# A change to a kernel

A Trainium2 kernel in raw Bass. Each change is traced through the code before it is run; then its result is given, and at the end why.

## The inputs

From the reference program:

~~~python
kernel_name = 'mk_gps_d1_gnn_r8_370fe0'
~~~

The reference program's inputs, by name, type and shape:

~~~text
x: float32 [6250, 256]
src: int32 [106250]
dst: int32 [106250]
L0_gnn_W1: float32 [256, 512]
L0_gnn_attn_l1: float32 [8, 64]
L0_gnn_attn_r1: float32 [8, 64]
L0_gnn_W2: float32 [512, 256]
L0_gnn_attn_l2: float32 [1, 256]
L0_gnn_attn_r2: float32 [1, 256]
L0_mix_Wq: float32 [256, 256]
L0_mix_Wkv: float32 [512, 256]
L0_mix_Wproj: float32 [256, 256]
L0_mix_bproj: float32 [256]
L0_ffn_Wr: float32 [256, 8]
L0_ffn_br: float32 [8]
L0_ffn_W1: float32 [8, 256, 256]
L0_ffn_b1: float32 [8, 256]
L0_ffn_g1: float32 [8, 256]
L0_ffn_be1: float32 [8, 256]
L0_ffn_m1: float32 [8, 256]
L0_ffn_v1: float32 [8, 256]
L0_ffn_W2: float32 [8, 256, 256]
L0_ffn_b2: float32 [8, 256]
L0_ffn_g2: float32 [8, 256]
L0_ffn_be2: float32 [8, 256]
L0_ffn_m2: float32 [8, 256]
L0_ffn_v2: float32 [8, 256]
L0_ffn_Wo: float32 [8, 256, 256]
L0_ffn_bo: float32 [8, 256]
~~~

## The kernel

This version passes the check below. Parts that the changes do not touch are left out, as marked.

~~~python
import concourse.bass as bass
from concourse import mybir
from contextlib import ExitStack
F32 = mybir.dt.float32
BF16 = mybir.dt.bfloat16
I32 = mybir.dt.int32
ALU = mybir.AluOpType
ACT = mybir.ActivationFunctionType
AX = mybir.AxisListType
P = 128
NODES = 6250
D = 256
NB = 49
NP = NB * P
EDGES = 106250
G = 17
# ... lines 17 to 25 left out
GB = 7
GN = GB * P // 2
assert P * T >= EDGES and NP >= NODES and NB % GB == 0
class Layer:
    def __init__(self, name, heads, width, act_heads):
        self.name, self.heads, self.width = name, heads, width
        self.dim = width // heads
        self.table = width + 8
        self.row = width + 2 * heads
        self.den = width
        self.max = width + heads
        self.act_heads = act_heads
L1 = Layer("l1", 8, 512, 5)
L2 = Layer("l2", 1, 256, 1)
def wait(eng, sem, value):
    if not isinstance(value, int) or value > 0:
        eng.wait_ge(sem, value)
def sweep(eng, body, first=None):
    body(0, 0, 0)
    body(1, 1, 0)
    with eng.Fori(1, NB // 2, 1) as t:
        body(t * 2, 0, t)
        body(t * 2 + 1, 1, t)
    body(NB - 1, 0, NB // 2)
# ... lines 50 to 55 stand in the diff
        self.passed = passed
    def __call__(self, ins):
        ins.then_inc(self.sem, 1)
        self.n += 1
        return ins
    def done(self):
        self.eng.wait_ge(self.sem, self.base + self.n)
    def block(self, n, per):
        self.base, self.n, self.per = n * per, 0, per
    def end(self):
        assert self.n == self.per, (self.n, self.per)
def broad(ap, n):
    return ap.unsqueeze(len(ap.shape)).to_broadcast([*ap.shape, n])
class Scope:
    def __init__(self, nc, tag):
        self.nc, self.tag, self.stack, self.held = nc, tag, ExitStack(), []
# ... lines 72 to 80 left out
    def sb(self, name, shape, dt=F32):
        return self.stack.enter_context(self.nc.sbuf_tensor(f"{self.tag}_{name}", shape, dt))
    def ps(self, name, shape, dt=F32):
        return self.stack.enter_context(self.nc.psum_tensor(f"{self.tag}_{name}", shape, dt))
    def sem(self, name):
        self.held.append(self.nc.alloc_semaphore(f"{self.tag}_{name}"))
        return self.held[-1]
    def sems(self, name, n=2):
        return [self.sem(f"{name}{i}") for i in range(n)]
    def block(self):
        return self.stack.enter_context(self.nc.Block())
def node_pass(nc, a, k):
    with Scope(nc, "na") as s:
# ... lines 94 to 103 left out
        lo_i = s.sb("lo_i", [P, T], I32)
        hi = s.sb("hi", [P, T])
# ... lines 106 to 112 stand in the diff
        sd = s.sb("sd", [P, NB])
        rstd = s.sb("rstd", [P, NB])
        xn = s.sb("xn", [P, 2, D])
        xt = s.sb("xt", [P, 2, 2, P])
        frow = s.sb("frow", [P, 2, L1.table])
# ... lines 118 to 122 left out
        qexp = s.sb("qexp", [P, 2, D])
# ... lines 124 to 126 left out
        p_q = s.ps("p_q", [P, 512])
# ... lines 128 to 130 left out
        loaded, edges_in = s.sem("loaded"), s.sem("edges_in")
        iota_made, step = s.sem("iota_made"), s.sem("step")
        const_ready, wlr_ready = s.sem("const_ready"), s.sem("wlr_ready")
        x_in = s.sems("x_in", GB)
        passed, mv_ready, rstd_ready = s.sem("passed"), s.sem("mv_ready"), s.sem("rstd_ready")
        xn_ready, t_ready, xt_ready = s.sem("xn_ready"), s.sem("t_ready"), s.sem("xt_ready")
        proj_ready, q_ready = s.sem("proj_ready"), s.sem("q_ready")
        row_copied, row_out = s.sem("row_copied"), s.sems("row_out")
        kmin_ready, kexp_ready, kv_ready = s.sem("kmin_ready"), s.sem("kexp_ready"), s.sem("kv_ready")
        qmin_ready, qexp_ready, q_kept = s.sem("qmin_ready"), s.sem("qexp_ready"), s.sem("q_kept")
# ... lines 141 to 143 left out
        block = s.block()
        @block.sync
        def _(sp):
            for i in range(GB):
                n = i * GB
                sp.dma_start(x[:, n:n + GB, :], a["x"][n * P:(n + GB) * P, :].rearrange("(n p) d -> p n d", p=P)
                             ).then_inc(x_in[i], 16)
            sp.dma_start(k.dst[:, :], a["dst"]).then_inc(edges_in, 16)
            sp.dma_start(k.src[:, :], a["src"]).then_inc(edges_in, 16)
            sp.dma_start(w1[:, :, :], a["w1"].rearrange("(k p) n -> p k n", p=P)).then_inc(loaded, 16)
            sp.dma_start(wkv[:, :, :], a["wkv"].rearrange("(k p) n -> p k n", p=P)).then_inc(loaded, 16)
            sp.dma_start(wq[:, :, :], a["wq"].rearrange("(k p) n -> p k n", p=P)).then_inc(loaded, 16)
            sp.dma_start(alr[:, 0, :], a["al1"].to_broadcast([P, 512])).then_inc(loaded, 16)
            sp.dma_start(alr[:, 1, :], a["ar1"].to_broadcast([P, 512])).then_inc(loaded, 16)
            sp.wait_ge(blanked, 1)
            starts = a["starts"].rearrange("(p c t) h -> p c (t h)", p=P, c=GB)
# ... lines 160 to 165 stand in the diff
            nc.gpsimd.iota(iop_i[:, :], [[0, 1]], base=0, channel_multiplier=1).then_inc(iota_made, 1)
            nc.gpsimd.memset(blank[:, :], 0.0).then_inc(blanked, 1)
        @block.vector
        def _(dve):
            c = Steps(dve, step, passed)
# ... lines 171 to 183 left out
            dve.wait_ge(loaded, 5 * 16)
# ... lines 185 to 206 left out
            def norm(n, b):
                wait(dve, t_ready, n - 1)
                nc.vector.tensor_scalar(xn[:, b, :], x[:, bass.ds(n, 1), :].rearrange("p a d -> p (a d)"),
                                        mv[:, bass.ds(n, 1), 0:1].rearrange("p a d -> p (a d)"),
                                        rstd[:, bass.ds(n, 1)], ALU.subtract, ALU.mult).then_inc(xn_ready, 1)
            norm(0, 0)
            def vec(n, b, use):
# ... lines 214 to 228 left out
                nc.vector.tensor_scalar(qmin[:, b, :], p_q[:, 0:D], 0.0, None, ALU.min).then_inc(qmin_ready, 1)
                nc.vector.tensor_copy(vext[:, b, :, 0:P], p_kv[b][:, D:2 * D].rearrange("p (m v) -> p m v", m=2))
                wait(dve, row_out[b], use * 16)
                nc.vector.tensor_copy(frow[:, b, 512:520], p_q[:, D:D + 8])
                nc.vector.tensor_copy(k.er[:, bass.ds(n, 1), :].rearrange("p a h -> p (a h)"),
                                      p_q[:, D + 8:D + 16]).then_inc(lr_copied, 1)
                dve.wait_ge(kexp_ready, n + 1)
# ... lines 236 to 244 stand in the diff
            c(nc.vector.memset(k.cbd[:, :, :], 0.0))
            c(nc.vector.memset(k.kbd[:, :, :], 0.0))
            c.done()
            for m in range(2):
                at = m * (P + 1)
                for h in range(P // MH):
                    r = slice(h * MH, (h + 1) * MH)
                    nc.vector.tensor_copy(k.cbd[r, m, r], p_c[r, at + h * MH:at + (h + 1) * MH])
                    c(nc.vector.tensor_copy(k.kbd[r, m, r], p_c[r, at + P:at + P + 1].to_broadcast([MH, MH])))
# ... lines 254 to 256 left out
        def _(act):
            act.wait_ge(mv_ready, 1)
            nc.scalar.activation(sd[:, :], rstd[:, :], ACT.Sqrt).then_inc(rstd_ready, 1)
            def sca(n, b, use):
                act.wait_ge(t_ready, n + 1)
                wait(act, proj_ready, n - 1)
                nc.scalar.copy(xt[:, b, :, :], p_t[b][:, 0:D].rearrange("p (m v) -> p m v", m=2)).then_inc(xt_ready, 1)
                act.wait_ge(kmin_ready, n + 1)
                nc.scalar.activation(kexp[:, b, :], kmin[:, b, :], ACT.Exp).then_inc(kexp_ready, 1)
                act.wait_ge(qmin_ready, n + 1)
                nc.scalar.activation(qexp[:, b, :], qmin[:, b, :], ACT.Exp).then_inc(qexp_ready, 1)
                wait(act, row_out[b], use * 16)
                nc.scalar.copy(frow[:, b, 0:512], p_f[b][:, :]).then_inc(row_copied, 1)
                act.wait_ge(row_copied, n + 1)
                act.wait_ge(lr_copied, n + 1)
                act.dma_start(a["table1"][bass.ds(n * P, P), :], frow[:, b, :]).then_inc(row_out[b], 16)
# ... lines 273 to 278 left out
        def _(pe):
# ... lines 280 to 285 left out
            def products(n, b):
# ... lines 287 to 318 left out
            pe.wait_ge(loaded, 5 * 16)
            nc.tensor.matmul(p_acc[:, 0:CW + P], zero[:, 0:P], zero[:, :], start=True, stop=False, skip_group_check=True)
            transposes(0, 0)
            def mat(n, b, use):
                if not (isinstance(n, int) and n == NB - 1):
                    transposes(n + 1, 1 - b)
                products(n, b)
                count(n, b)
                if not (isinstance(n, int) and n == 0):
                    context(n - 1, 1 - b)
            sweep(pe, mat)
# ... lines 330 to 332 left out
def scatter_starts(nc, a, k, pool, done):
    for n in range(NB):
        nc.gpsimd.indirect_dma_start(
# ... lines 336 to 345 stand in the diff
        ones = s.sb("ones", [P, P])
        below = s.sb("below", [NB, NB])
        cum = s.sb("cum", [NB, P])
        lead = s.sb("lead", [NB, 1])
        place = s.sb("place", [NB, 3, P])
# ... lines 351 to 385 stand in the diff
            scatter_starts(nc, a, k, pool, scattered)
        @block.vector
        def _(dve):
            c = Steps(dve, step)
            nc.vector.memset(nxt[:, :], -1).then_inc(nxt_set, 1)
# ... lines 391 to 393 left out
            c(nc.vector.tensor_tensor_scan(cum[:, :], ones[0:NB, :], k.hist[:, :], 0.0, ALU.mult, ALU.add))
# ... lines 395 to 400 left out
            nc.vector.tensor_scalar(own_row[:, :], k.ident[:, :], own[:, 0:1], None, ALU.mult).then_inc(sum_asked, 1)
            dve.wait_ge(nxt_in, 16)
# ... lines 403 to 430 left out
            c(nc.vector.tensor_tensor(cross[:, :], cross[:, :], k.has[:, :], ALU.mult))
            c(nc.vector.tensor_scalar(strip[:, 0, :], strip[:, 0, :], -float(P), None, ALU.add))
            c.done()
# ... lines 434 to 457 stand in the diff
            nc.tensor.matmul(p_s[:, 0:P], ones[:, :], own_row[:, :], start=True, stop=True)
            nc.tensor.matmul(p_s[0:NB, P:P + 1], below[:, :], cum[:, P - 1:P], start=True, stop=True).then_inc(summed, 1)
            pe.wait_ge(turn_asked, 1)
# ... lines 461 to 484 stand in the diff
    table, er_table, sums, tails = a["table" + i_], a["er" + i_], a["sums" + i_], a["tails" + i_]
    G1 = G + 1
    with Scope(nc, "e" + i_) as s:
# ... lines 488 to 490 left out
        rows = s.sb("rows", [P, 2, G, L.table])
# ... lines 492 to 509 left out
        sc = s.sb("sc", [P, 2, H])
# ... lines 511 to 514 left out
        p_t = s.ps("p_t", [P, 512])
        p_d = s.ps("p_d", [P, 512])
        er_in, er0_in, step, er_ready = s.sem("er_in"), s.sem("er0_in"), s.sem("step"), s.sem("er_ready")
        idx_ready, rows_in = s.sem("idx_ready"), s.sems("rows_in")
        passed, passed_sp, d_ready, wr_ready = s.sem("passed"), s.sem("passed_sp"), s.sem("d_ready"), s.sem("wr_ready")
        scaled, summed = s.sem("scaled"), s.sem("summed")
        dm_ready, den_ready = s.sems("dm_ready"), s.sem("den_ready")
        stored = s.sems("stored")
        max_asked, max_spread = s.sem("max_asked"), s.sem("max_spread")
# ... lines 524 to 540 stand in the diff
            sp.wait_ge(tail_out, 32)
            sp.wait_ge(stored[0], 16 * NB)
            sp.wait_ge(stored[1], 16 * NB)
        @block.gpsimd
        def _(pool):
            nc.gpsimd.indirect_dma_start(out=er0[:, :], out_offset=None, in_=er_table,
                                         in_offset=bass.IndirectOffsetOnAxis(ap=k.dst[:, 0:1], axis=0)).then_inc(er0_in, 16)
            def gather(n, b, use):
                wait(pool, summed, (n - 1) * G)
                nc.gpsimd.sem_inc(passed)
                nc.gpsimd.tensor_copy(idx[:, b, :], k.src[:, bass.ds(n * G, G)]).then_inc(idx_ready, 1)
                pool.wait_ge(idx_ready, n + 1)
                nc.gpsimd.sem_inc(passed)
                for g in range(G):
                    nc.gpsimd.indirect_dma_start(out=rows[:, b, g, :], out_offset=None, in_=table,
                                                 in_offset=bass.IndirectOffsetOnAxis(ap=idx[:, b, g:g + 1], axis=0)
                                                 ).then_inc(rows_in[b], 16)
            sweep(pool, gather)
        @block.vector
        def _(dve):
# ... lines 561 to 582 left out
            def batch(n, b, use):
# ... lines 584 to 604 left out
                nc.vector.tensor_tensor(d[:, :, 1:G1], eext[:, :, 1:G1], mext[:, b, :, 1:G1], ALU.subtract).then_inc(d_ready, 1)
# ... lines 606 to 609 left out
                wait(dve, stored[0], n * 16)
# ... lines 611 to 619 left out
                c(nc.vector.tensor_tensor(wr[:, b, :, 0:1], wr[:, b, :, 0:1], dext[:, 1 - b, :, G:G1], ALU.mult))
                dve.wait_ge(scaled, n * G + 1)
                nc.vector.tensor_tensor(ring[:, 0, 0, 0:W], ring[:, 0, 0, 0:W], rows[:, b, 0, 0:W], ALU.add).then_inc(summed, 1)
                c.done()
                nc.vector.tensor_tensor_scan(dext[:, b, :, :].rearrange(flat), kext[:, :, :].rearrange(flat),
                                             wr[:, b, :, :].rearrange(flat), 0.0, ALU.mult, ALU.add).then_inc(den_ready, 1)
                for i, (c0, c1) in enumerate(HALVES):
# ... lines 627 to 632 stand in the diff
                        nc.vector.scalar_tensor_tensor(ring[:, i, j - c0, 0:W], prev, kext[:, 0, j + 1:j + 2],
                                                       rows[:, b, j, 0:W], ALU.mult, ALU.add).then_inc(summed, 1)
                c.end()
            sweep(dve, batch)
            c.base, c.n = NB * per + start, 0
# ... lines 638 to 640 left out
            c(nc.vector.tensor_scalar(om[:, :], k.open[:, :], -1.0, BIG, ALU.add, ALU.mult))
# ... lines 642 to 654 left out
            nc.vector.tensor_tensor(sc[:, 0, :], mm[:, :], gm[:, :], ALU.subtract).then_inc(exp_asked, 1)
# ... lines 656 to 664 left out
            nc.vector.tensor_copy(tl[:, L.max:R], gm[:, :]).then_inc(tail_ready, 1)
        @block.scalar
        def _(act):
            def weights(n, b, use):
                act.wait_ge(d_ready, n + 1)
                wait(act, summed, (n - 1) * G)
                nc.scalar.activation(wr[:, b, :, :].rearrange("p h j -> p (h j)"),
                                     d[:, :, :].rearrange("p h j -> p (h j)"), ACT.Exp).then_inc(wr_ready, 1)
                act.wait_ge(wr_ready, n + 1)
                for i, (c0, c1) in enumerate(HALVES):
                    for j in range(c0, c1):
                        for h in range(AH):
                            at = slice(h * dim, (h + 1) * dim)
# ... lines 678 to 681 left out
                    wait(act, stored[i], n * 16)
                    nc.scalar.copy(ring[:, i, 0:c1 - c0, W:W + H], dext[:, b, :, 1 + c0:1 + c1].rearrange("p h j -> p j h"))
                    nc.scalar.copy(ring[:, i, 0:c1 - c0, L.max:R],
                                   mext[:, b, :, 1 + c0:1 + c1].rearrange("p h j -> p j h")).then_inc(dm_ready[i], 1)
            act.wait_ge(er_ready, 1)
            sweep(act, weights)
            act.wait_ge(exp_asked, 1)
# ... lines 689 to 694 stand in the diff
                last = nc.tensor.matmul(p_m[i][:, 0:w], ones[:, :], diag[:, 4 * i:min(4 * i + 4, H), :].rearrange("p h v -> p (h v)"),
# ... lines 696 to 700 left out
def join_maxima(nc, c, L, rows, m, d):
    c(nc.vector.tensor_tensor(m, rows[:, 0, L.max:L.row], rows[:, 1, L.max:L.row], ALU.max))
    c.done()
    return nc.vector.tensor_tensor(d, rows[:, :, L.max:L.row], m.unsqueeze(1).to_broadcast([P, 2, L.heads]), ALU.subtract)
JOIN_STEPS = 7
def join_sums(nc, c, L, rows, s, q, rec, has, out):
    H, W = L.heads, L.width
# ... lines 708 to 717 left out
    for i in range(2):
        v = rows[:, i, 0:W].rearrange("p (h e) -> p h e", h=H)
        c(nc.vector.tensor_tensor(v, v, broad(q[:, i, :], L.dim), ALU.mult))
    c.done()
    return nc.vector.tensor_tensor(out, rows[:, 0, 0:W], rows[:, 1, 0:W], ALU.add)
def hidden_pass(nc, a, k):
    L = L1
    with Scope(nc, "hi") as s:
        w2 = s.sb("w2", [P, 4, D])
# ... lines 727 to 738 stand in the diff
        ex = s.sb("ex", [P, 2, 512])
        hid = s.sb("hid", [P, 2, 512])
        ht = s.sb("ht", [P, 2, 4, P])
        frow = s.sb("frow", [P, 2, L2.table])
# ... lines 743 to 749 stand in the diff
        scattered, step1, step2 = s.sem("scattered"), s.sem("step1"), s.sem("step2")
        block = s.block()
        @block.sync
        def _(sp):
            sp.dma_start(w2[:, :, :], a["w2"].rearrange("(k p) n -> p k n", p=P)).then_inc(loaded, 16)
            sp.dma_start(alr[:, 0, :], a["al2"].to_broadcast([P, D])).then_inc(loaded, 16)
            sp.dma_start(alr[:, 1, :], a["ar2"].to_broadcast([P, D])).then_inc(loaded, 16)
        def scatter(pool, n):
            pool.wait_ge(er_kept, n + 1)
            nc.gpsimd.indirect_dma_start(
                out=a["starts"], out_offset=bass.IndirectOffsetOnAxis(ap=k.first[:, n:n + 1], axis=0),
                in_=k.er[:, n, :], in_offset=None, bounds_check=P * T - 1, oob_is_err=False).then_inc(scattered, 16)
# ... lines 762 to 769 stand in the diff
                                                 ).then_inc(rows_in[b], 16)
                if n >= 4:
                    scatter(pool, n - 4)
            for n in range(NB - 4, NB):
                scatter(pool, n)
            pool.wait_ge(scattered, 16 * NB)
        @block.vector
        def _(dve):
            c, c1, c2 = Steps(dve, step), Steps(dve, step1), Steps(dve, step2)
            c(nc.vector.memset(wlr[:, :, :], 0.0))
            c.done()
            dve.wait_ge(loaded, 48)
            for lr in range(2):
                c(nc.vector.tensor_tensor(prod[:, :, :], w2[:, :, :], alr[:, lr:lr + 1, :].to_broadcast([P, 4, D]), ALU.mult))
                c.done()
# ... lines 785 to 822 stand in the diff
                nc.scalar.copy(ht[:, b, :, :].rearrange("p k v -> p (k v)"), p_t[b][:, :]).then_inc(ht_ready, 1)
                act.wait_ge(f_ready, n + 1)
                wait(act, row_out[b], use * 16)
                nc.scalar.copy(frow[:, b, :], p_f[b][:, 0:L2.table]).then_inc(row_copied, 1)
                nc.scalar.copy(k.er[:, bass.ds(n, 1), :].rearrange("p a h -> p (a h)"),
# ... lines 828 to 845 stand in the diff
            act.wait_ge(er_out, 16)
            act.wait_ge(row_out[0], 16 * (NB // 2 + 1))
            act.wait_ge(row_out[1], 16 * (NB // 2))
        @block.tensor
        def _(pe):
            pe.wait_ge(loaded, 48)
            pe.wait_ge(wlr_ready, 1)
            def mat(n, b, use):
                pe.wait_ge(hid_ready, n + 1)
                wait(pe, ht_ready, n - 1)
                for kt in range(4):
                    last = nc.tensor.transpose(p_t[b][:, kt * P:(kt + 1) * P], hid[:, b, kt * P:(kt + 1) * P], k.ident[:, :])
                last.then_inc(t_ready, 1)
                pe.wait_ge(ht_ready, n + 1)
                wait(pe, er_kept, n - 1)
                for kt in range(4):
                    nc.tensor.matmul(p_f[b][:, 0:D], ht[:, b, kt, :], w2[:, kt, :], start=kt == 0, stop=kt == 3)
                for kt in range(4):
                    last = nc.tensor.matmul(p_f[b][:, D:D + 16], ht[:, b, kt, :], wlr[:, kt, :], start=kt == 0, stop=kt == 3)
                last.then_inc(f_ready, 1)
            sweep(pe, mat)
def final_pass(nc, a, k):
    L = L2
    GR = NB // GB
    FILLS = 9 * 4
    with Scope(nc, "fi") as s:
# ... lines 872 to 878 left out
        rows = s.sb("rows", [P, GB, 2, L.row])
        m = s.sb("m", [P, GB, 1])
        d = s.sb("d", [P, GB, 2, 1])
        sc = s.sb("sc", [P, GB, 2, 1])
        q = s.sb("q", [P, GB, 2, 1])
        rec = s.sb("rec", [P, GB, 1])
        agg = s.sb("agg", [P, GB, D])
        res = s.sb("res", [P, GB, D])
# ... lines 887 to 904 left out
        p_t = [s.ps(f"p_t{i}", [P, 512]) for i in range(2)]
        loaded, bn_in, step, bn_ready = s.sem("loaded"), s.sem("bn_in"), s.sem("step"), s.sem("bn_ready")
        sd_asked, sd_done, passed = s.sem("sd_asked"), s.sem("sd_done"), s.sem("passed")
        rows_in, res_in, joined = s.sems("rows_in", GB), s.sem("res_in"), s.sem("joined")
        d_ready, sc_ready, x_ready = s.sem("d_ready"), s.sem("sc_ready"), s.sem("x_ready")
        xn_ready, t_ready, xt_ready = s.sem("xn_ready"), s.sem("t_ready"), s.sem("xt_ready")
        gate_ready, lg_ready, lge_ready = s.sem("gate_ready"), s.sem("lg_ready"), s.sem("lge_ready")
        w_ready, wt_turned, wt_ready = s.sem("w_ready"), s.sem("wt_turned"), s.sem("wt_ready")
# ... lines 913 to 926 stand in the diff
                sp.dma_start(res[:, :, :], a["res"][bass.ds(g * (GB * P), GB * P), :].rearrange("(n p) d -> p n d", p=P)
                             ).then_inc(res_in, 16)
            def first():
                load(0, 0, 0)
                for i, name in enumerate(("b1", "g1", "be1", "m1", "v1", "b2", "g2", "be2", "m2", "v2")):
                    sp.dma_start(bn[:, i, :], a[name].rearrange("p e k -> p (e k)")).then_inc(bn_in, 16)
                for i, name in enumerate(("f1", "f2", "fo")):
                    sp.dma_start(wf[i][:, :, :, :], a[name].rearrange("e (k p) n -> p e k n", p=P)).then_inc(loaded, 16)
                sp.dma_start(wr[:, :, :], a["wr"].rearrange("(k p) n -> p k n", p=P)).then_inc(loaded, 16)
                sp.dma_start(br[:, :], a["br"].to_broadcast([P, E])).then_inc(loaded, 16)
                sp.dma_start(bo[:, :], a["bo"]).then_inc(loaded, 16)
            def main(g, b, use, more):
                if more:
                    wait_apart(sp, nc.sync, x_ready, g + 1, passed)
                    load(g + 1, 1 - b, use + b)
                wait_apart(sp, nc.sync, y_added, (g + 1) * FILLS, passed)
                sp.dma_start(a["out"][bass.ds(g * (GB * P), GB * P), :].rearrange("(n p) d -> p n d", p=P),
                             y[:, b, :, :]).then_inc(y_out[b], 16)
            groups(sp, first, main)
            sp.wait_ge(y_out[0], 16 * (GR // 2 + 1))
            sp.wait_ge(y_out[1], 16 * (GR // 2))
# ... lines 948 to 956 left out
        def _(dve):
# ... lines 958 to 978 left out
            def maxima(g):
                for i in range(GB):
                    dve.wait_ge(rows_in[i], g * 32 + 32)
                    join_maxima(nc, c, L, rows[:, i, :, :], m[:, i, :], d[:, i, :, :]).then_inc(d_ready, 1)
            def sums(g, b, use, blocks):
# ... lines 984 to 1044 left out
            def first():
                prepare(0)
                maxima(0)
                sums(0, 0, 0, range(GB))
                spread(0)
                norm(0, 0)
                gate_logits(0)
                gate_weights(0, 0)
                assert c.n == PER, c.n
            def main(g, b, use, more):
# ... lines 1055 to 1072 left out
        def _(act):
# ... lines 1074 to 1076 left out
            def exponents(g):
                for i in range(GB):
                    act.wait_ge(d_ready, g * GB + (i + 1))
                    wait(act, joined, g * GB + (i + 1 - GB))
                    nc.scalar.activation(sc[:, i, :, :], d[:, i, :, :], ACT.Exp).then_inc(sc_ready, 1)
# ... lines 1082 to 1106 left out
            def first():
                exponents(0)
                root(0)
                turned(0, 0)
                gates(0)
                weights(0, 0)
            def main(g, b, use, more):
# ... lines 1114 to 1130 left out
        def _(pe):
# ... lines 1132 to 1183 left out
            def first():
                transposes(0, 0)
                gate(0, 0)
                turn_weights(0, 0)
            def main(g, b, use, more):
                outputs(g, b, -1)
                layer(g, b, 0, 0)
                for e in range(E):
                    layer(g, b, e, 1)
                    if more and e == 6:
                        transposes(g + 1, 1 - b)
                    if more and e == 7:
                        gate(g + 1, 1 - b)
                    if e < E - 1:
                        layer(g, b, e + 1, 0)
                    outputs(g, b, e)
                if more:
                    turn_weights(g + 1, 1 - b)
            groups(pe, first, main)
def gps_kernel(nc, a):
    with Scope(nc, "k") as k:
# ... lines 1205 to 1213 left out
        k.first = k.sb("first", [P, NB], I32)
        k.last = k.sb("last", [P, NB], I32)
        k.tail = k.sb("tail", [P, NB], I32)
# ... lines 1217 to 1235 stand in the diff
def kernel(**inputs):
    import numpy as np
# ... lines 1238 to 1270 left out
~~~

## The check

Each version is built for the chip and then run in the instruction-level simulator with its race detector on. The run must end, and the outputs must be finite and agree with the reference within bounds. A version can fail by a data race, a semaphore race, a deadlock, NaN or inf, wrong values, a read of memory that it has not written, or a refusal by the build. The simulator fills memory that was never written with NaN and refuses most reads of bytes that still belong to an earlier tile.

## Change 1, to the kernel above

~~~diff
--- before.py
+++ after.py
@@ -50,6 +50,15 @@
 def wait_apart(eng, own, sem, value, passed):
     eng.wait_ge(sem, value)
     own.sem_inc(passed)
+def groups(eng, first, main):
+    last = NB // GB - 1
+    first()
+    main(0, 0, 0, True)
+    with eng.Fori(0, (last - 2) // 2, 1) as t:
+        main(t * 2 + 1, 1, t, True)
+        main(t * 2 + 2, 0, t + 1, True)
+    main(last - 1, 1, (last - 1) // 2, True)
+    main(last, 0, last // 2, False)
 class Steps:
     def __init__(self, eng, sem, passed=None):
         self.eng, self.sem, self.base, self.n = eng, sem, 0, 0
@@ -106,7 +115,9 @@
         lo = s.sb("lo", [P, T])
         oneh = s.sb("oneh", [P, 2, G, NB], BF16)
         onel = s.sb("onel", [P, 2, G, P], BF16)
-        x = k.x
+        x = s.sb("x", [P, NB, D])
+        qt = s.sb("qt", [P, 2, D])
+        q_out, passed_sp = s.sems("q_out"), s.sem("passed_sp")
         blank = s.sb("blank", [P, T // GB * 8])
         stats = s.sb("stats", [P, NB, 6])
         mv = s.sb("mv", [P, NB, 2])
@@ -160,6 +171,12 @@
             for i in range(GB):
                 sp.dma_start(starts[:, i, :], blank[:, :]).then_inc(blank_out, 16)
             sp.wait_ge(blank_out, 16 * GB)
+            def keep_queries(n, b, use):
+                wait_apart(sp, nc.sync, q_kept, n + 1, passed_sp)
+                sp.dma_start(a["qt"][bass.ds(n * P, P), :], qt[:, b, :]).then_inc(q_out[b], 16)
+            sweep(sp, keep_queries)
+            sp.wait_ge(q_out[0], 16 * (NB // 2 + 1))
+            sp.wait_ge(q_out[1], 16 * (NB // 2))
         @block.gpsimd
         def _(pool):
             nc.gpsimd.iota(io_i[:, :], [[1, P]], base=0, channel_multiplier=0).then_inc(iota_made, 1)
@@ -236,9 +253,9 @@
                 nc.vector.scalar_tensor_tensor(kphi[:, b, :], p_kv[b][:, 0:D], 0.0, kexp[:, b, :],
                                                ALU.max, ALU.add).then_inc(kv_ready, 1)
                 dve.wait_ge(qexp_ready, n + 1)
+                wait(dve, q_out[b], use * 16)
                 nc.vector.scalar_tensor_tensor(
-                    k.qt[:, :, bass.ds(n * P, P)], p_q[:, 0:D].rearrange("p (m v) -> p m v", m=2), 0.0,
-                    qexp[:, b, :].rearrange("p (m v) -> p m v", m=2), ALU.max, ALU.add).then_inc(q_kept, 1)
+                    qt[:, b, :], p_q[:, 0:D], 0.0, qexp[:, b, :], ALU.max, ALU.add).then_inc(q_kept, 1)
             sweep(dve, vec)
             dve.wait_ge(acc_ready, 1)
             c.base, c.n = start, 0
@@ -336,10 +353,8 @@
             out=a["starts"], out_offset=bass.IndirectOffsetOnAxis(ap=k.first[:, n:n + 1], axis=0),
             in_=k.er[:, n, :], in_offset=None, bounds_check=P * T - 1, oob_is_err=False).then_inc(done, 16)
     pool.wait_ge(done, 16 * NB)
-def attention_pass(nc, a, k):
+def index_pass(nc, a, k):
     with Scope(nc, "at") as s:
-        wproj = s.sb("wproj", [P, 2, D])
-        bproj = s.sb("bproj", [P, D])
         nxt = s.sb("nxt", [P, 1], I32)
         own = s.sb("own", [P, 1])
         own_row = s.sb("own_row", [P, P])
@@ -351,35 +366,18 @@
         pl = s.sb("pl", [P, 3, NB])
         strip = s.sb("strip", [P, 2, NB])
         cross = s.sb("cross", [P, NB])
-        xb = s.sb("xb", [P, 2, D])
-        dmax = s.sb("dmax", [P, 2, D])
-        drec = s.sb("drec", [P, 2, D])
-        att = s.sb("att", [P, 2, 2, P])
-        res = s.sb("res", [P, 2, D])
-        p_ad = [s.ps(f"p_ad{i}", [P, 512]) for i in range(2)]
-        p_o = [s.ps(f"p_o{i}", [P, 512]) for i in range(2)]
         p_s = s.ps("p_s", [P, 512])
         p_r = s.ps("p_r", [P, 512])
-        loaded, step, nxt_in, nxt_set = s.sem("loaded"), s.sem("step"), s.sem("nxt_in"), s.sem("nxt_set")
+        step, nxt_in, nxt_set = s.sem("step"), s.sem("nxt_in"), s.sem("nxt_set")
         sum_asked, summed = s.sem("sum_asked"), s.sem("summed")
         turn_asked, turned = s.sem("turn_asked"), s.sem("turned")
         index_ready, scattered = s.sem("index_ready"), s.sem("scattered")
-        ad_ready, att_ready, o_ready = s.sem("ad_ready"), s.sem("att_ready"), s.sem("o_ready")
-        xb_ready, res_ready, res_out, passed = s.sem("xb_ready"), s.sem("res_ready"), s.sems("res_out"), s.sem("passed")
         block = s.block()
         @block.sync
         def _(sp):
             sp.wait_ge(nxt_set, 1)
             sp.dma_start(nxt[0:P - 1, :], a["dst"][1:P, 0:1],
                          allow_slow_non_contiguous=True).then_inc(nxt_in, 16)
-            sp.dma_start(wproj[:, :, :], a["wproj"].rearrange("(k p) n -> p k n", p=P)).then_inc(loaded, 16)
-            sp.dma_start(bproj[:, :], a["bproj"].to_broadcast([P, D])).then_inc(loaded, 16)
-            def store(n, b, use):
-                wait_apart(sp, nc.sync, res_ready, n + 1, passed)
-                sp.dma_start(a["res"][bass.ds(n * P, P), :], res[:, b, :]).then_inc(res_out[b], 16)
-            sweep(sp, store)
-            sp.wait_ge(res_out[0], 16 * (NB // 2 + 1))
-            sp.wait_ge(res_out[1], 16 * (NB // 2))
         @block.gpsimd
         def _(pool):
             pool.wait_ge(index_ready, 1)
@@ -434,24 +432,6 @@
             c(nc.vector.tensor_tensor(strip[:, 0, :], strip[:, 0, :], cross[:, :], ALU.mult))
             c.done()
             nc.vector.tensor_scalar(k.tail[:, :], strip[:, 0, :], float(P), None, ALU.add).then_inc(index_ready, 1)
-            start = c.n
-            dve.wait_ge(loaded, 32)
-            def vec(n, b, use):
-                c.base, c.n = n * 3 + start, 0
-                dve.wait_ge(ad_ready, n + 1)
-                c(nc.vector.tensor_scalar(dmax[:, b, :], p_ad[b][:, D:2 * D], 1e-6, None, ALU.max))
-                c(nc.vector.tensor_tensor(xb[:, b, :], k.x[:, bass.ds(n, 1), :].rearrange("p a d -> p (a d)"),
-                                          bproj[:, :], ALU.add))
-                c.done()
-                c(nc.vector.reciprocal(drec[:, b, :], dmax[:, b, :]))
-                c.done()
-                wait(dve, o_ready, n - 1)
-                nc.vector.tensor_tensor(att[:, b, :, :].rearrange("p m v -> p (m v)"), p_ad[b][:, 0:D], drec[:, b, :],
-                                        ALU.mult).then_inc(att_ready, 1)
-                dve.wait_ge(o_ready, n + 1)
-                wait(dve, res_out[b], use * 16)
-                nc.vector.tensor_tensor(res[:, b, :], p_o[b][:, 0:D], xb[:, b, :], ALU.add).then_inc(res_ready, 1)
-            sweep(dve, vec)
         @block.tensor
         def _(pe):
             pe.wait_ge(sum_asked, 1)
@@ -461,24 +441,76 @@
             for i in range(3):
                 last = nc.tensor.transpose(p_r[:, i * NB:(i + 1) * NB], place[:, i, :], k.ident[0:NB, 0:NB])
             last.then_inc(turned, 1)
-            pe.wait_ge(loaded, 32)
-            def sums(n, b):
-                wait(pe, att_ready, n - 1)
-                for m in range(2):
-                    q = k.qt[:, m:m + 1, bass.ds(n * P, P)].rearrange("p a v -> p (a v)")
-                    nc.tensor.matmul(p_ad[b][:, m * P:(m + 1) * P], k.cbd[:, m, :], q, start=True, stop=True)
-                    last = nc.tensor.matmul(p_ad[b][:, D + m * P:D + (m + 1) * P], k.kbd[:, m, :], q, start=True, stop=True)
-                last.then_inc(ad_ready, 1)
-            sums(0, 0)
-            def mat(n, b, use):
-                if not (isinstance(n, int) and n == NB - 1):
-                    sums(n + 1, 1 - b)
-                pe.wait_ge(att_ready, n + 1)
-                wait(pe, res_ready, n - 1)
-                for m in range(2):
-                    last = nc.tensor.matmul(p_o[b][:, 0:D], att[:, b, m, :], wproj[:, m, :], start=m == 0, stop=m == 1)
-                last.then_inc(o_ready, 1)
-            sweep(pe, mat)
+class Attention:
+    def __init__(self, nc, a, k, s):
+        self.nc, self.a, self.k = nc, a, k
+        self.wproj = s.sb("wproj", [P, 2, D])
+        self.bproj = s.sb("bproj", [P, D])
+        self.q = s.sb("q", [P, 2, D])
+        self.x = s.sb("x", [P, 2, D])
+        self.xb = s.sb("xb", [P, 2, D])
+        self.dmax = s.sb("dmax", [P, 2, D])
+        self.att = s.sb("att", [P, 2, 2, P])
+        self.res = s.sb("res", [P, 2, D])
+        self.p_ad = [s.ps(f"p_ad{i}", [P, 512]) for i in range(2)]
+        self.p_o = [s.ps(f"p_o{i}", [P, 512]) for i in range(2)]
+        self.loaded, self.step, self.passed = s.sem("mix_loaded"), s.sem("mix_step"), s.sem("mix_passed")
+        self.q_in, self.x_in, self.res_out = s.sems("q_in"), s.sems("x_in"), s.sems("res_out")
+        self.ad_ready, self.att_ready, self.o_ready = s.sem("ad_ready"), s.sem("att_ready"), s.sem("o_ready")
+        self.res_ready, self.x_added = s.sem("res_ready"), s.sem("x_added")
+    def load_weights(self, sp):
+        a = self.a
+        sp.dma_start(self.wproj[:, :, :], a["wproj"].rearrange("(k p) n -> p k n", p=P)).then_inc(self.loaded, 16)
+        sp.dma_start(self.bproj[:, :], a["bproj"].to_broadcast([P, D])).then_inc(self.loaded, 16)
+    def load(self, sp, n, b):
+        at = bass.ds(n * P, P)
+        if not isinstance(n, int) or n >= 2:
+            wait_apart(sp, self.nc.sync, self.ad_ready, n - 1, self.passed)
+            wait_apart(sp, self.nc.sync, self.res_ready, n - 1, self.passed)
+        sp.dma_start(self.q[:, b, :], self.a["qt"][at, :]).then_inc(self.q_in[b], 16)
+        sp.dma_start(self.x[:, b, :], self.a["x"][at, :]).then_inc(self.x_in[b], 16)
+    def store(self, sp, n, b):
+        wait_apart(sp, self.nc.sync, self.res_ready, n + 1, self.passed)
+        sp.dma_start(self.a["res"][bass.ds(n * P, P), :], self.res[:, b, :]).then_inc(self.res_out[b], 16)
+    def stored(self, sp):
+        sp.wait_ge(self.res_out[0], 16 * (NB // 2 + 1))
+        sp.wait_ge(self.res_out[1], 16 * (NB // 2))
+    def quotient(self, dve, n, b, use):
+        nc, c = self.nc, Steps(dve, self.step)
+        c.base = n * 2
+        dve.wait_ge(self.ad_ready, n + 1)
+        c(nc.vector.tensor_scalar(self.dmax[:, b, :], self.p_ad[b][:, D:2 * D], 1e-6, None, ALU.max))
+        c.done()
+        c(nc.vector.reciprocal(self.dmax[:, b, :], self.dmax[:, b, :]))
+        c.done()
+        nc.vector.tensor_tensor(self.att[:, b, :, :].rearrange("p m v -> p (m v)"), self.p_ad[b][:, 0:D],
+                                self.dmax[:, b, :], ALU.mult).then_inc(self.att_ready, 1)
+    def residual(self, dve, n, b, use):
+        nc = self.nc
+        if isinstance(n, int) and n == 0:
+            dve.wait_ge(self.loaded, 32)
+        dve.wait_ge(self.o_ready, n + 1)
+        dve.wait_ge(self.x_in[b], use * 16 + 16)
+        wait(dve, self.res_out[b], use * 16)
+        nc.vector.tensor_tensor(self.xb[:, b, :], self.p_o[b][:, 0:D], self.x[:, b, :], ALU.add).then_inc(self.x_added, 1)
+        dve.wait_ge(self.x_added, n + 1)
+        nc.vector.tensor_tensor(self.res[:, b, :], self.xb[:, b, :], self.bproj[:, :], ALU.add).then_inc(self.res_ready, 1)
+    def products(self, pe, n, b, use):
+        nc, k = self.nc, self.k
+        if isinstance(n, int) and n == 0:
+            pe.wait_ge(self.loaded, 32)
+        pe.wait_ge(self.q_in[b], use * 16 + 16)
+        wait(pe, self.att_ready, n - 1)
+        for m in range(2):
+            q = self.q[:, b, m * P:(m + 1) * P]
+            nc.tensor.matmul(self.p_ad[b][:, m * P:(m + 1) * P], k.cbd[:, m, :], q, start=True, stop=True)
+            last = nc.tensor.matmul(self.p_ad[b][:, D + m * P:D + (m + 1) * P], k.kbd[:, m, :], q, start=True, stop=True)
+        last.then_inc(self.ad_ready, 1)
+        pe.wait_ge(self.att_ready, n + 1)
+        wait(pe, self.res_ready, n - 1)
+        for m in range(2):
+            last = nc.tensor.matmul(self.p_o[b][:, 0:D], self.att[:, b, m, :], self.wproj[:, m, :], start=m == 0, stop=m == 1)
+        last.then_inc(self.o_ready, 1)
 def edge_pass(nc, a, k, L):
     H, W, R, dim, AH = L.heads, L.width, L.row, L.dim, L.act_heads
     i_ = L.name[1]
@@ -524,17 +556,27 @@
         exp_asked, exp_done = s.sem("exp_asked"), s.sem("exp_done")
         tail_asked, tail_summed = s.sem("tail_asked"), s.sem("tail_summed")
         tail_ready, tail_out = s.sem("tail_ready"), s.sem("tail_out")
+        mix = Attention(nc, a, k, s) if L is L2 else None
         block = s.block()
         @block.sync
         def _(sp):
             sp.dma_start(er[:, :, :], a["starts"].rearrange("(p t) h -> p t h", p=P)).then_inc(er_in, 16)
             out = sums.rearrange("(p t) r -> p t r", p=P)
+            if mix:
+                mix.load_weights(sp)
+                mix.load(sp, 0, 0)
             def store(n, b, use):
+                if mix and not (isinstance(n, int) and n == NB - 1):
+                    mix.load(sp, n + 1, 1 - b)
                 for i, (c0, c1) in enumerate(HALVES):
                     wait_apart(sp, nc.sync, summed, n * G + c1, passed_sp)
                     wait_apart(sp, nc.sync, dm_ready[i], n + 1, passed_sp)
                     sp.dma_start(out[:, bass.ds(n * G + c0, c1 - c0), :], ring[:, i, 0:c1 - c0, :]).then_inc(stored[i], 16)
+                if mix:
+                    mix.store(sp, n, b)
             sweep(sp, store)
+            if mix:
+                mix.stored(sp)
             sp.wait_ge(tail_ready, 1)
             sp.dma_start(tails[0:P, :], tl[:, :]).then_inc(tail_out, 16)
             sp.dma_start(tails[P:P + 1, :], none[:, :]).then_inc(tail_out, 16)
@@ -627,6 +669,10 @@
                     if i == 1:
                         wait(dve, stored[1], n * 16)
                     for j in range(max(c0, 1), c1):
+                        if mix and j == 3:
+                            mix.quotient(dve, n, b, use)
+                        if mix and j == 12:
+                            mix.residual(dve, n, b, use)
                         prev = ring[:, i, j - c0 - 1, 0:W] if j > c0 else ring[:, 1 - i, LENGTH[1 - i] - 1, 0:W]
                         dve.wait_ge(scaled, n * G + (j + 1))
                         dve.wait_ge(summed, n * G + j)
@@ -689,6 +735,8 @@
             nc.scalar.activation(sc[:, 1, :], sc[:, 0, :], ACT.Exp).then_inc(exp_done, 1)
         @block.tensor
         def _(pe):
+            if mix:
+                sweep(pe, lambda n, b, use: mix.products(pe, n, b, use))
             pe.wait_ge(max_asked, 1)
             for i in range((H + 3) // 4):
                 w = min(4, H) * P
@@ -727,12 +775,12 @@
         alr = s.sb("alr", [P, 2, D])
         prod = s.sb("prod", [P, 4, D])
         wlr = s.sb("wlr", [P, 4, 16])
-        rows = s.sb("rows", [P, 2, 2, L.row])
-        m = s.sb("m", [P, 2, 8])
-        d = s.sb("d", [P, 2, 2, 8])
-        sc = s.sb("sc", [P, 2, 2, 8])
-        q = s.sb("q", [P, 2, 2, 8])
-        rec = s.sb("rec", [P, 2, 8])
+        rows = s.sb("rows", [P, 2 * GB, 2, L.row])
+        m = s.sb("m", [P, GB, 8])
+        d = s.sb("d", [P, GB, 2, 8])
+        sc = s.sb("sc", [P, 2, GB, 2, 8])
+        q = s.sb("q", [P, 2, GB, 2, 8])
+        rec = s.sb("rec", [P, GB, 8])
         agg = s.sb("agg", [P, 2, 512])
         pos = s.sb("pos", [P, 2, 512])
         neg = s.sb("neg", [P, 2, 512])
@@ -743,7 +791,7 @@
         p_t = [s.ps(f"p_t{i}", [P, 512]) for i in range(2)]
         p_f = [s.ps(f"p_f{i}", [P, 512]) for i in range(2)]
         loaded, step, wlr_ready = s.sem("loaded"), s.sem("step"), s.sem("wlr_ready")
-        rows_in, d_ready, sc_ready = s.sems("rows_in"), s.sem("d_ready"), s.sem("sc_ready")
+        rows_in, d_ready, sc_ready = s.sems("rows_in", 2 * GB), s.sem("d_ready"), s.sem("sc_ready")
         agg_ready, neg_ready, pos_ready, ex_ready = s.sem("agg_ready"), s.sem("neg_ready"), s.sem("pos_ready"), s.sem("ex_ready")
         hid_ready, t_ready, ht_ready, f_ready = s.sem("hid_ready"), s.sem("t_ready"), s.sem("ht_ready"), s.sem("f_ready")
         er_kept, row_copied, row_out, er_out = s.sem("er_kept"), s.sem("row_copied"), s.sems("row_out"), s.sem("er_out")
@@ -762,8 +810,8 @@
         @block.gpsimd
         def _(pool):
             for n in range(NB):
-                b = n % 2
-                wait(pool, agg_ready, n - 1)
+                b = n % (2 * GB)
+                wait(pool, agg_ready, n - 2 * GB + 1)
                 for i, (at, src) in enumerate([(k.last, a["sums1"]), (k.tail, a["tails1"])]):
                     nc.gpsimd.indirect_dma_start(out=rows[:, b, i, :], out_offset=None, in_=src,
                                                  in_offset=bass.IndirectOffsetOnAxis(ap=at[:, n:n + 1], axis=0)
@@ -785,38 +833,62 @@
                 last = c(nc.vector.tensor_reduce(wlr[:, :, 8 * lr:8 * lr + 1], prod[:, :, :], AX.X, ALU.add))
                 c.done()
             nc.vector.memset(prod[:, 0, 0:1], 0.0).then_inc(wlr_ready, 1)
-            def maxima(n, b, use):
-                c1.base, c1.n = n, 0
-                dve.wait_ge(rows_in[b], use * 32 + 32)
-                wait(dve, sc_ready, n - 1)
-                join_maxima(nc, c1, L, rows[:, b, :, :], m[:, b, :], d[:, b, :, :]).then_inc(d_ready, 1)
+            def shares(g, gb):
+                c1.block(g, 6)
+                at = rows[:, gb * GB:(gb + 1) * GB, :, :]
+                for i in range(GB):
+                    if not isinstance(g, int):
+                        dve.wait_ge(rows_in[gb * GB + i], (g - gb) * 16 + 32)
+                    else:
+                        dve.wait_ge(rows_in[gb * GB + i], g // 2 * 32 + 32)
+                c1(nc.vector.tensor_tensor(m[:, :, :], at[:, :, 0, L.max:L.row], at[:, :, 1, L.max:L.row], ALU.max))
+                c1.done()
+                wait(dve, sc_ready, g)
+                nc.vector.tensor_tensor(d[:, :, :, :], at[:, :, :, L.max:L.row],
+                                        m[:, :, :].unsqueeze(2).to_broadcast([P, GB, 2, 8]), ALU.subtract).then_inc(d_ready, 1)
+                dve.wait_ge(sc_ready, g + 1)
+                c1(nc.vector.tensor_tensor(q[:, gb, :, :, :], at[:, :, :, L.den:L.max], sc[:, gb, :, :, :], ALU.mult))
+                c1.done()
+                c1(nc.vector.tensor_tensor(rec[:, :, :], q[:, gb, :, 0, :], q[:, gb, :, 1, :], ALU.add))
+                c1.done()
+                c1(nc.vector.reciprocal(rec[:, :, :], rec[:, :, :]))
+                c1.done()
+                c1(nc.vector.tensor_tensor(rec[:, :, :], rec[:, :, :], broad(k.has[:, bass.ds(g * GB, GB)], 8), ALU.mult))
+                c1.done()
+                c1(nc.vector.tensor_tensor(q[:, gb, :, :, :], sc[:, gb, :, :, :],
+                                           rec[:, :, :].unsqueeze(2).to_broadcast([P, GB, 2, 8]), ALU.mult))
+                c1.done()
+                c1.end()
             def elu(n, b):
                 dve.wait_ge(ex_ready, n + 1)
                 wait(dve, t_ready, n - 1)
                 nc.vector.scalar_tensor_tensor(hid[:, b, :], ex[:, b, :], -1.0, pos[:, b, :], ALU.add,
                                                ALU.add).then_inc(hid_ready, 1)
-            def vec(n, b, use):
-                if not (isinstance(n, int) and n == NB - 1):
-                    maxima(n + 1, 1 - b, use + b)
-                c2.block(n, JOIN_STEPS)
-                dve.wait_ge(sc_ready, n + 1)
-                wait(dve, ex_ready, n - 1)
-                join_sums(nc, c2, L, rows[:, b, :, :], sc[:, b, :, :], q[:, b, :, :], rec[:, b, :],
-                          k.has[:, bass.ds(n, 1)], agg[:, b, :]).then_inc(agg_ready, 1)
-                c2.end()
-                dve.wait_ge(agg_ready, n + 1)
-                nc.vector.tensor_scalar(neg[:, b, :], agg[:, b, :], 0.0, None, ALU.min).then_inc(neg_ready, 1)
-                if not (isinstance(n, int) and n == 0):
-                    elu(n - 1, 1 - b)
-            maxima(0, 0, 0)
-            sweep(dve, vec)
+            def main(g, gb, gu, more):
+                for i in range(GB):
+                    n, b = g * GB + i, (gb + i) % 2
+                    at = rows[:, gb * GB + i, :, :]
+                    for j in range(2):
+                        v = at[:, j, 0:512].rearrange("p (h e) -> p h e", h=8)
+                        last = nc.vector.tensor_tensor(v, v, broad(q[:, gb, i, j, :], L.dim), ALU.mult)
+                    last.then_inc(step2, 1)
+                    dve.wait_ge(step2, n + 1)
+                    wait(dve, ex_ready, n - 1)
+                    nc.vector.tensor_tensor(agg[:, b, :], at[:, 0, 0:512], at[:, 1, 0:512], ALU.add).then_inc(agg_ready, 1)
+                    if not (isinstance(n, int) and n == 0):
+                        elu(n - 1, 1 - b)
+                    dve.wait_ge(agg_ready, n + 1)
+                    nc.vector.tensor_scalar(neg[:, b, :], agg[:, b, :], 0.0, None, ALU.min).then_inc(neg_ready, 1)
+                    if more and i == 5:
+                        shares(g + 1, 1 - gb)
+            groups(dve, lambda: shares(0, 0), main)
             elu(NB - 1, 0)
         @block.scalar
         def _(act):
-            def exponents(n, b):
-                act.wait_ge(d_ready, n + 1)
-                wait(act, agg_ready, n - 1)
-                nc.scalar.activation(sc[:, b, :, :], d[:, b, :, :], ACT.Exp).then_inc(sc_ready, 1)
+            def exponents(g, gb):
+                act.wait_ge(d_ready, g + 1)
+                wait(act, agg_ready, (g - 1) * GB)
+                nc.scalar.activation(sc[:, gb, :, :, :], d[:, :, :, :], ACT.Exp).then_inc(sc_ready, 1)
             def out(n, b, use):
                 act.wait_ge(t_ready, n + 1)
                 wait(act, f_ready, n - 1)
@@ -828,18 +900,19 @@
                                p_f[b][:, D + 8:D + 16]).then_inc(er_kept, 1)
                 act.wait_ge(row_copied, n + 1)
                 act.dma_start(a["table2"][bass.ds(n * P, P), :], frow[:, b, :]).then_inc(row_out[b], 16)
-            def sca(n, b, use):
-                if not (isinstance(n, int) and n == NB - 1):
-                    exponents(n + 1, 1 - b)
-                act.wait_ge(agg_ready, n + 1)
-                wait(act, hid_ready, n - 1)
-                nc.scalar.activation(pos[:, b, :], agg[:, b, :], ACT.Relu)
-                act.wait_ge(neg_ready, n + 1)
-                nc.scalar.activation(ex[:, b, :], neg[:, b, :], ACT.Exp).then_inc(ex_ready, 1)
-                if not (isinstance(n, int) and n == 0):
-                    out(n - 1, 1 - b, use - 1 + b)
-            exponents(0, 0)
-            sweep(act, sca)
+            def main(g, gb, gu, more):
+                for i in range(GB):
+                    n, b = g * GB + i, (gb + i) % 2
+                    act.wait_ge(agg_ready, n + 1)
+                    wait(act, hid_ready, n - 1)
+                    nc.scalar.activation(pos[:, b, :], agg[:, b, :], ACT.Relu)
+                    act.wait_ge(neg_ready, n + 1)
+                    nc.scalar.activation(ex[:, b, :], neg[:, b, :], ACT.Exp).then_inc(ex_ready, 1)
+                    if more and i == 5:
+                        exponents(g + 1, 1 - gb)
+                    if not (isinstance(n, int) and n == 0):
+                        out(n - 1, 1 - b, gu * GB + (gb * GB + i - 1) // 2)
+            groups(act, lambda: exponents(0, 0), main)
             out(NB - 1, 0, NB // 2)
             act.wait_ge(er_kept, NB)
             act.dma_start(a["er2"].rearrange("(n p) h -> p n h", p=P), k.er[:, :, :]).then_inc(er_out, 16)
@@ -913,14 +986,6 @@
         h_filled, h_kept = s.sem("h_filled"), s.sem("h_kept")
         y_filled, y_added, y_out = s.sem("y_filled"), s.sem("y_added"), s.sems("y_out")
         block = s.block()
-        def groups(eng, first, main):
-            first()
-            main(0, 0, 0, True)
-            with eng.Fori(0, (GR - 3) // 2, 1) as t:
-                main(t * 2 + 1, 1, t, True)
-                main(t * 2 + 2, 0, t + 1, True)
-            main(GR - 2, 1, (GR - 2) // 2, True)
-            main(GR - 1, 0, (GR - 1) // 2, False)
         @block.sync
         def _(sp):
             def load(g, b, use):
@@ -1217,19 +1282,16 @@
         k.has = k.sb("has", [P, NB])
         k.group = k.sb("group", [P, P])
         k.open = k.sb("open", [P, 1])
-        with Scope(nc, "kq") as q:
-            k.x = q.sb("x", [P, NB, D])
-            k.qt = q.sb("qt", [P, 2, NP])
-            k.cbd = q.sb("cbd", [P, 2, P])
-            k.kbd = q.sb("kbd", [P, 2, P])
-            node_pass(nc, a, k)
-            attention_pass(nc, a, k)
+        k.cbd = k.sb("cbd", [P, 2, P])
+        k.kbd = k.sb("kbd", [P, 2, P])
+        node_pass(nc, a, k)
+        index_pass(nc, a, k)
         edge_pass(nc, a, k, L1)
         hidden_pass(nc, a, k)
         edge_pass(nc, a, k, L2)
         final_pass(nc, a, k)
 _SHAPES = {
-    "table1": (NP, L1.table), "table2": (NP, L2.table), "er1": (NP, 8), "er2": (NP, 8), "res": (NP, D),
+    "table1": (NP, L1.table), "table2": (NP, L2.table), "er1": (NP, 8), "er2": (NP, 8), "qt": (NP, D), "res": (NP, D),
     "starts": (P * T, 8), "sums1": (P * T, L1.row), "sums2": (P * T, L2.row),
     "tails1": (P + 1, L1.row), "tails2": (P + 1, L2.row),
 }
~~~

### Trace

1. The hunks, in order.
 - `groups` becomes a module function using `last = NB // GB - 1`.
 - node_pass: `x` local, `qt [P,2,D]` plus `q_out`, `passed_sp`; sync queue stores `qt` to DRAM; DVE writes `qt[:, b, :]`.
 - `attention_pass` becomes `index_pass`: the attention buffers, banks, semaphores and its store, vec and mat loops go.
 - New class `Attention`: eight SBUF buffers, four PSUM banks, semaphores, methods for sync, DVE and PE.
 - edge_pass: `mix` for L2 on sync, in the DVE batch at j = 3 and j = 12, and on PE.
 - hidden_pass: `rows` has 14 slots, `rows_in` 14 semaphores, `m,d,sc,q,rec` per group of 7; pool slot and wait; DVE `shares` and `main`; ACT `exponents` per group and `main`.
 - final_pass loses its local `groups`; gps_kernel moves `cbd` and `kbd` to `k`; `"qt"` joins `_SHAPES`.

2. `groups`: NB // GB = 7, so `last` = 6. It runs main(0,0,0), then Fori of (6-2)//2 = 2 trips giving g = 1,2,3,4, then main(5,1,2) and main(6,0,3,False). The old text had (GR-3)//2 = 2 and the same ends. The schedule of final_pass is unchanged.

3. node_pass `qt`: is slot b overwritten before its store lands? For n = 2, `wait(dve, q_out[b], use * 16)` waits for 16, the store of n = 0. The store itself follows `wait_apart(sp, nc.sync, q_kept, n + 1, passed_sp)`. At the end sync waits for 16*25 and 16*24, matching 25 even and 24 odd blocks. The queue reaches this loop after its blanks, whose waits need only early memsets. This closes, and the DRAM `qt` is complete before the pass ends.

4. index_pass: the removed waits all belong to removed attention work. `index_ready`, `summed` and `turned` stay. `nxt_in` keeps its 16 from the one remaining DMA. `cbd` and `kbd` live in `k`, written in node_pass, so they survive until edge pass L2.

5. `Attention.load`: slot b is refilled for n after `ad_ready >= n-1` and `res_ready >= n-1`, so both readers of block n-2 have finished. For n = 2 the values are 1 and 1; for n = 48 they are 47 and 47. The reader waits `use * 16 + 16`: 16 at n = 0, 32 at n = 2, 400 at n = 48. Only one DMA per slot semaphore is in flight.

6. `quotient` no longer waits on `o_ready` before writing `att[b]`. Does it overwrite what PE reads for n-2? `residual` for n-2 already waited `o_ready >= n-1` on the same DVE queue, so that matmul is complete. `dmax` in place has `c.done()` on each side, with base n*2 and two counts. `p_ad[b]` is rewritten only after `att_ready >= n-1`, and `p_o[b]` after `res_ready >= n-1`. `xb[b]` follows `o_ready >= n+1`, which PE signals after that `res_ready` wait. These close.

7. Does sync hang in the L2 edge pass? store(n) issues load(n+1), needing blocks through n-1 only, then waits for ring sums of batch n, then `res_ready >= n+1`. Batch n at j = 3 needs q of block n, loaded at store(n-1), and for n = 0 before the sweep. Nothing in batch n needs sync to pass store(n). No cycle there.

8. Space: `Attention` adds 15 KiB per partition to the L2 pass, whose row is 264 floats against L1's 520. Four banks join `p_t`, `p_d` and `p_m`; for L2 the printed loop uses one `p_m`. Other allocations are left out, so the total cannot be formed. Hidden `rows` is 14*2*528*4 = 59136 bytes; the printed neighbours are a few KiB each.

9. Hidden `shares`: `c1.block(g, 6)` and the calls are max, product, sum, reciprocal, times has, product: six. The row waits: g = 0 gives 32, symbolic g = 2 with gb = 0 gives 2*16+32 = 64, g = 3 with gb = 1 gives 64, g = 6 gives 3*32+32 = 128. Each slot gets 32 per use, so these are right. For g = 0, DVE must see `rows_in[0]` to `rows_in[6]` all at 32 before any `main`.

10. Pool loop: at n = 0..13 the `agg_ready` value n-13 is at most 0, so no wait there. At n = 14 it needs 1, block 0 summed, which protects the slot. But is the rest of the body compatible with a whole group being needed first? The unchanged lines are `if n >= 4:` and `scatter(pool, n - 4)`, and scatter begins with `pool.wait_ge(er_kept, n + 1)`.

11. Run by hand. Pool issues gathers for n = 0,1,2,3, then 4, then scatter(0) and stops at `er_kept >= 1`. Gathers for n = 5 and 6 sit behind that wait on the same in-order stream, so `rows_in[5]` and `rows_in[6]` stay 0.

12. Who raises `er_kept`? Only ACT's copy in `out`, whose first call, out(0), comes in main(0) at i = 1. It stands behind `agg_ready >= 2` and needs `t_ready` and `f_ready`. `agg_ready` is raised only in DVE's main, after `shares(0, 0)`, which is held at `dve.wait_ge(rows_in[5], 32)`. ACT itself starts in `exponents(0, 0)` at `d_ready >= 1`, also from `shares`. So pool waits for ACT, ACT for DVE, and DVE for pool. Before the change, maxima was per block and needed only row n+1, so the lag of four sufficed.

13. Weighing: steps 3 to 7 leave ordered accesses in the passes that precede hidden_pass, and the unknown space total gives no fault. The cycle of steps 10 to 12 is fixed by program order and counts, on every schedule. The forecast is a hang in hidden_pass: pool at `er_kept >= 1`, DVE at `rows_in[5]`.

Verdict before the run: it deadlocks (chance of passing: 3 in 100).

### Result

The version deadlocked.

~~~text
DeadlockException: Deadlock detected!
simulate(): machine quiescent with 48 timeline(s) still parked — deadlock:
  core 0 I-2633: parked on SemWait { wait: SyncWait { sync_type: semaphore, id: 127, ant_name: Some("hi_er_kept"), wait_mode: sem_ge_imm, wait_value: Some(1), wait_reg: None }, receive_overhead_ns: 8 }
  core 0 I-3147: parked on SemWait { wait: SyncWait { sync_type: semaphore, id: 108, ant_name: Some("hi_rows_in5"), wait_mode: sem_ge_imm, wait_value: Some(32), wait_reg: None }, receive_overhead_ns: 11 }
  core 0 I-3698: parked on SemWait { wait: SyncWait { sync_type: semaphore, id: 117, ant_name: Some("hi_d_ready"), wait_mode: sem_ge_imm, wait_value: Some(1), wait_reg: None }, receive_overhead_ns: 8 }
[cut]
~~~

## Trying a fix

Steps 10 to 12 found this: the pool parks at `hi_er_kept` 1, the vector engine at `hi_rows_in5` 32, the scalar engine at `hi_d_ready` 1. The scatter lag must cover the group lookahead, nine blocks at least; `2 * GB` matches the row slots.

~~~diff
--- before.py
+++ after.py
@@ -817,7 +817,7 @@
                                                  in_offset=bass.IndirectOffsetOnAxis(ap=at[:, n:n + 1], axis=0)
                                                  ).then_inc(rows_in[b], 16)
-                if n >= 4:
-                    scatter(pool, n - 4)
-            for n in range(NB - 4, NB):
+                if n >= 2 * GB:
+                    scatter(pool, n - 2 * GB)
+            for n in range(NB - 2 * GB, NB):
                 scatter(pool, n)
             pool.wait_ge(scattered, 16 * NB)
~~~

`shares(g + 1)` needs the gather of block 7g + 13; the scatters before it now end at block 7g - 2, while ACT has kept blocks through 7g + 3. The first group meets no scatter. All 49 scatters still run, each from its own columns of `k.er`, and no space is added. What remains is a second fault in the new hidden loops or the L2 edge pass, which the run never reached; their printed counts close. Chance of passing: 85 in 100.

The patched version passed the check.

The pass confirms that no wait cycle is left and that the later passes also complete; a chip was not tried. The patch cures the fault and keeps the grouped shares and the 14 row slots. It gives up early scatters: 15 instead of 5 now stand behind the last gather, the one in the body at n = 48 and those of the closing loop. A lag of nine would meet the same bound by the count of the printed waits, though no run tested it.

## Why change 1 failed

A stream stopped at a wait issues nothing behind it, so a load that stands behind the wait cannot help to end it. The rule comes from the code's order and the runs. Before the change, `maxima(n + 1, ...)` needed one block ahead, so a lag of four protected the same scatter lines. A chip would hang too: the Trainium skill's page on debugging hangs lists unsatisfiable semaphore waits as a cause.

The trace in hindsight. The forecast of a hang was right, and steps 10 to 12 decided it. Step 3 is false in "whose waits need only early memsets": `sp.wait_ge(blank_out, 16 * GB)` also waits for 112 from seven DMAs; the closure stands, since those DMAs need only `blanked`. Step 13 is false in "in the passes that precede hidden_pass": steps 5 to 7 treat the second `edge_pass`, which `gps_kernel` calls after `hidden_pass`; the forecast does not rest on it. Step 8 rested on left-out allocations and said that no total could be formed; the build reached simulation, which settles that space doubt. The first run stopped in `hidden_pass`, so it says nothing of the second `edge_pass`; the patched version, which keeps those lines, passed through it, in line with steps 5 to 7.

To carry over. When a consumer is changed to wait for a whole group of loads before its first result, check, in the stream that issues the loads, every wait that cannot end until the group has arrived, whether on that result or on work that stands behind it in another stream, and count whether the group's last load still precedes it.
